# A change to a kernel

A Trainium2 kernel in raw Bass. Each change is traced through the code before it is run; then its result is given, and at the end why.

## The inputs

The reference program's inputs, by name, type and shape:

~~~text
x: float32 [32, 256, 256]
adj: float32 [256, 256]
L0_gnn_w3_w: float32 [256, 512]
L0_gnn_w3_b: float32 [256]
L0_gnn_u3_w: float32 [256, 256]
L0_gnn_u3_b: float32 [256]
L0_gnn_w4_w: float32 [256, 512]
L0_gnn_w4_b: float32 [256]
L0_gnn_w5_w: float32 [256, 512]
L0_gnn_w5_b: float32 [256]
L0_gnn_u5_w: float32 [256, 256]
L0_gnn_u5_b: float32 [256]
L1_gnn_Wq: float32 [256, 256]
L1_gnn_Wk: float32 [256, 256]
L1_gnn_Wv: float32 [256, 256]
L2_gnn_weight: float32 [256, 256]
L2_gnn_bias: float32 [256]
L3_gnn_weight: float32 [256, 256]
L3_gnn_bias: float32 [256]
~~~

## The kernel

This version passes the check below. Parts that the changes do not touch are left out, as marked.

~~~python
from contextlib import ExitStack
import concourse.bass as bass
from concourse import mybir
P = 128
F32 = mybir.dt.float32
F32R = mybir.dt.float32r
ALU = mybir.AluOpType
ACT = mybir.ActivationFunctionType
AX = mybir.AxisListType
EPS = 1e-5
TINY = 1.1754944e-38
class Split:
    def __init__(self, hi, lo):
        self.hi, self.lo = hi, lo
class State:
    def __init__(self, sb, sem, name, full, by_graph):
        self.feat = sb(f"{name}_feat", full)
        self.feat_hi, self.feat_lo = sb(f"{name}_feat_hi", full, F32R), sb(f"{name}_feat_lo", full, F32R)
        self.node_hi, self.node_lo = sb(f"{name}_node_hi", by_graph, F32R), sb(f"{name}_node_lo", by_graph, F32R)
        self.s_feat = sem(f"{name}_s_feat")
        self.s_feat_hi, self.s_feat_lo = sem(f"{name}_s_feat_hi"), sem(f"{name}_s_feat_lo")
        self.s_turned = sem(f"{name}_s_turned")
        self.s_node_hi, self.s_node_lo = sem(f"{name}_s_node_hi"), sem(f"{name}_s_node_lo")
class Lane:
    def __init__(self, sb, psum, sem, name, state, full):
        self.state = state
        self.ps0, self.ps1 = psum(f"{name}_ps0", full), psum(f"{name}_ps1", full)
        self.a_hi, self.a_lo = sb(f"{name}_a_hi", full, F32R), sb(f"{name}_a_lo", full, F32R)
        self.gate = sb(f"{name}_gate", full)
        self.rh_hi, self.rh_lo = sb(f"{name}_rh_hi", full, F32R), sb(f"{name}_rh_lo", full, F32R)
        self.z = sb(f"{name}_z", full)
        self.kept = sb(f"{name}_kept", full)
        self.cand = sb(f"{name}_cand", full)
        self.s_mixed = sem("{}_s_mixed".format(name))
        self.s_a_hi = sem("{}_s_a_hi".format(name))
        self.s_a_lo = sem("{}_s_a_lo".format(name))
        self.s_base = sem("{}_s_base".format(name))
        self.s_reset = sem("{}_s_reset".format(name))
        self.s_r = sem("{}_s_r".format(name))
        self.s_rh = sem("{}_s_rh".format(name))
        self.s_rh_hi = sem("{}_s_rh_hi".format(name))
        self.s_rh_lo = sem("{}_s_rh_lo".format(name))
        self.s_update = sem("{}_s_update".format(name))
        self.s_z = sem("{}_s_z".format(name))
        self.s_kept = sem("{}_s_kept".format(name))
        self.s_cand = sem("{}_s_cand".format(name))
# ... lines 47 to 58 stand in the diff
        self.y_hi, self.y_lo = per_graph(lane.rh_hi), per_graph(lane.rh_lo)
        self.v_hi, self.v_lo = v
        self.rel, self.rel_sq = per_graph(lane.gate), per_graph(lane.z)
        self.rel_hi, self.rel_lo = rel_split
        self.sq_sum = sq_sum
        G, N = sq_sum.shape[1:]
        C = N // P
        self.stats = sb(name + "_stats", [P, G, C, 6])
        self.moments = sb(name + "_moments", [P, G, C, 2])
# ... lines 68 to 86 stand in the diff
        self.s_v = sem(name + "_layer_v")
        self.s_v_hi = sem(name + "_layer_v_hi")
        self.s_v_lo = sem(name + "_layer_v_lo")
        self.s_rel = sem(name + "_layer_rel")
        self.s_masked = sem(name + "_layer_masked")
        self.s_rel_hi = sem(name + "_layer_rel_hi")
        self.s_rel_lo = sem(name + "_layer_rel_lo")
        self.s_rel_sq = sem(name + "_layer_rel_sq")
# ... lines 95 to 106 left out
def build(nc, x, adj, w3_w, w3_b, u3_w, u3_b, w4_w, w4_b, w5_w, w5_b, u5_w, u5_b, wq, wk, wv,
          l2_w, l2_b, l3_w, l3_b, out):
    B, N, D = x.shape
    C = N // P
    G = 2
    T = G * N
    PAIRS = B // G
    assert N == D and C == 2 and T == 512
    LAST = PAIRS - 1
    x_pairs = x.rearrange("(q g) (c p) d -> q p g c d", g=G, p=P)
    x_turnable = x.rearrange("b n d -> (b n) d").rearrange("(t r k) (c q i) -> t q k c r i", r=T // 32, k=32, q=4,
                                                            i=32)
    out_pairs = out.rearrange("(q g) (c p) d -> q p g c d", g=G, p=P)
    with ExitStack() as ctx:
        def sb(name, shape, dt=F32):
            return ctx.enter_context(nc.sbuf_tensor(name, shape, dt))
        def sem(name):
            return ctx.enter_context(nc.semaphore(name))
# ... lines 125 to 133 left out
        wvT = split_matrix("wvT")
        wqk = split_matrix("wqk")
        w2s = split_matrix("w2s")
        w3s = split_matrix("w3s")
        ident = sb("ident", [P, P])
        adj_nat = sb("adj_nat", [P, C, N])
# ... lines 140 to 146 left out
        bias_out = sb("bias_out", [P, 2, C, D])
        deg = sb("deg", [P, C])
        deg_floor = sb("deg_floor", [P, C])
# ... lines 150 to 155 stand in the diff
        state_b = State(sb, sem, "hb", [P, C, T], [P, G, C, D])
        front = Lane(sb, psum, sem, "f", state_f, [P, C, T])
        back = Lane(sb, psum, sem, "b", state_b, [P, C, T])
        def per_graph(t):
# ... lines 160 to 182 stand in the diff
        s_stored = sem("s_stored")
        s_load = {n: sem("s_load_" + n) for n in ("adj", "u3", "w4", "w3", "w5", "u5", "qk", "v", "l23", "bias", "bias_out")}
        s_consts, s_bias, s_halves = sem("s_consts"), sem("s_bias"), sem("s_halves")
# ... lines 186 to 191 stand in the diff
            return 8 * q + 2 * j + g + 1
        def conv(q, j, g=1):
            return 4 * q + 2 * j + g + 1
        prepared = [adjT, u3T, w4T, w34T, w5T, u5T, wvT, wqk, norm_adjT]
        def prep_bank(i):
            ps = (back.ps0, back.ps1)[i // 2 % 2]
            return ps[:, i % 2, :].rearrange("p (c n) -> p c n", c=C)
        def later(n):
            return not (isinstance(n, int) and n == 0)
        block = ctx.enter_context(nc.Block())
        @block.sync
        def _(sp):
            def rows(w):
                return w.rearrange("(c p) d -> p c d", p=P)
            sp.dma_start(adj_nat[:], rows(adj)).then_inc(s_load["adj"], 16)
            sp.dma_start(x_front[:], x_pairs[0]).then_inc(s_x_front, 16)
            sp.dma_start(u3_nat, rows(u3_w)).then_inc(s_load["u3"], 16)
            sp.dma_start(w4_nat, rows(w4_w)).then_inc(s_load["w4"], 16)
            sp.dma_start(w3_nat, rows(w3_w)).then_inc(s_load["w3"], 16)
            sp.dma_start(w5_nat, rows(w5_w)).then_inc(s_load["w5"], 16)
            sp.dma_start(u5_nat, rows(u5_w)).then_inc(s_load["u5"], 16)
            sp.dma_start(wv_nat, rows(wv)).then_inc(s_load["v"], 16)
            sp.dma_start(wq_nat, rows(wq)).then_inc(s_load["qk"], 16)
            sp.dma_start(wk_nat, rows(wk)).then_inc(s_load["qk"], 16)
            sp.dma_start(w2_nat, rows(l2_w)).then_inc(s_load["l23"], 16)
            sp.dma_start(w3s_nat, rows(l3_w)).then_inc(s_load["l23"], 16)
            def load_front(p):
                if not later(p - 1):
                    sp.wait_ge(s_in_turned, upto(0))
                sp.wait_ge(state_f.s_node_lo, upto(2 * p - 2))
                sp.dma_start(x_front[:], x_pairs[p]).then_inc(s_x_front, 16)
            def load_blocks(p):
                if later(p - 1):
                    sp.wait_ge(state_f.s_feat, upto(2 * p - 2))
# ... lines 226 to 246 stand in the diff
        @block.gpsimd
        def _(pool):
            pool.memset(ident[:], 0.0).then_inc(s_consts, 1)
# ... lines 250 to 253 left out
            pool.affine_select(out=ident[:], in_=ident[:], compare_op=ALU.not_equal, fill=1.0, base=0,
                               pattern=[[-1, P]], channel_multiplier=1).then_inc(s_consts, 1)
            def inverse_std(Y, q, j, g):
                pool.wait_ge(Y.s_moments, ln(q, j, g))
# ... lines 258 to 263 stand in the diff
            def body(q):
# ... lines 265 to 305 left out
        def _(pe):
            def product(bank, stationary, moving, start=True, stop=True):
                terms = [(s, m) for (sh, sl), (mh, ml) in zip(stationary, moving)
                         for s, m in ((sh, mh), (sh, ml), (sl, mh))]
                for i, (s, m) in enumerate(terms):
                    last = pe.matmul(bank, s, m, start=start and i == 0, stop=stop and i == len(terms) - 1,
                                     skip_group_check=True)
                return last
            def columns(m, k):
                return [(m.hi[:, c, k * P:(k + 1) * P], m.lo[:, c, k * P:(k + 1) * P]) for c in range(C)]
            def whole(m):
                return [(m.hi[:, c, :], m.lo[:, c, :]) for c in range(C)]
            def graph_columns(hi, lo, g, k):
                return [(hi[:, g, c, k * P:(k + 1) * P], lo[:, g, c, k * P:(k + 1) * P]) for c in range(C)]
            def graph_whole(hi, lo, g):
                return [(hi[:, g, c, :], lo[:, g, c, :]) for c in range(C)]
            def turn_matrix(i, src):
                bank = prep_bank(i)
                for k in range(C):
                    for c in range(C):
                        last = pe.transpose(bank[:, k, c * P:(c + 1) * P], src[:, c, k * P:(k + 1) * P], ident[:])
                last.then_inc(s_prep, 1)
            def query_key_matrix():
                bank = prep_bank(7)
                for k in range(C):
                    for c in range(C):
                        last = pe.matmul(bank[:, k, :], wq_nat[:, c, k * P:(k + 1) * P], wk_nat[:, c, :],
                                         start=c == 0, stop=c == C - 1)
                last.then_inc(s_prep, 1)
            def turn_first(k):
                pe.wait_ge(s_x_front, 16)
                for g in range(G):
                    for c in range(C):
                        last = pe.transpose(front.ps0[:, k, g * N + c * P:g * N + (c + 1) * P],
                                            x_front[:, g, c, k * P:(k + 1) * P], ident[:])
                last.then_inc(s_in_turned, 1)
            def mix(L, n, k, pair=None):
                S = L.state
# ... lines 344 to 348 left out
                for g in range(G):
                    last = product(L.ps1[:, k, g * N:(g + 1) * N],
                                   graph_columns(S.node_hi, S.node_lo, g, k), whole(adjT))
                last.then_inc(L.s_mixed, 1)
            def base(L, n, k, pair=None):
                S = L.state
# ... lines 355 to 366 left out
            def update(L, n, k):
                pe.wait_ge(L.s_r, upto(n, k))
                product(L.ps0[:, k], columns(w34T, k), mixed(L), start=False).then_inc(L.s_update, 1)
            def candidate_mixed(L, n, k):
                pe.wait_ge(L.s_a_lo, upto(n))
                product(L.ps1[:, k], columns(w5T, k), mixed(L), stop=False)
            def candidate_reset(L, n, k):
                pe.wait_ge(L.s_rh_lo, upto(n))
                product(L.ps1[:, k], columns(u5T, k), [(L.rh_hi[:, c], L.rh_lo[:, c]) for c in range(C)],
                        start=False).then_inc(L.s_cand, 1)
            def turn(ps1, g, feat, done):
                for c in range(C):
                    for k in range(C):
                        last = pe.transpose(ps1[:, g, c * D + k * P:c * D + (k + 1) * P],
                                            feat[:, k, g * N + c * P:g * N + (c + 1) * P], ident[:])
                last.then_inc(done, 1)
# ... lines 383 to 412 stand in the diff
                pe.wait_ge(Y.s_v_lo, upto(q, g))
                pe.wait_ge(Y.s_sq_sum, upto(q, g))
                for c in range(C):
                    last = pe.matmul(Y.ps1[:, g, 2 * c:2 * c + 2], Y.sq_sum[:, g, c * P:(c + 1) * P], ones[:],
                                     start=True, stop=True, skip_group_check=True)
                last.then_inc(Y.s_norm, 1)
            def attend(Y, q, g):
                pe.wait_ge(Y.s_v_lo, upto(q, g))
                pe.wait_ge(Y.s_rel_lo, upto(q, g))
                for c in range(C):
                    last = product(Y.ps0[:, g, c * D:(c + 1) * D], graph_columns(Y.rel_hi, Y.rel_lo, g, c),
                                   graph_whole(Y.v_hi, Y.v_lo, g), start=c == 0)
                last.then_inc(Y.s_attended, 1)
            def mix_nodes(Y, q, j, g):
                pe.wait_ge(Y.s_x_lo, conv(q, j, g))
                if j == 0:
                    pe.wait_ge(Y.s_norm_sq, upto(q, g))
                for k in range(C):
                    last = product(Y.ps1[:, g, k * N:(k + 1) * N], graph_columns(Y.x_hi, Y.x_lo, g, k),
                                   whole((adjT, norm_adjT)[j]))
                last.then_inc(Y.s_ax, 1)
            def convolve(Y, q, j, g):
                pe.wait_ge(Y.s_filled, conv(q, j, g))
                pe.wait_ge(Y.s_ax_lo, conv(q, j, g))
                for c in range(C):
                    last = product(Y.ps0[:, g, c * D:(c + 1) * D], graph_columns(Y.y_hi, Y.y_lo, g, c),
                                   whole((w2s, w3s)[j]), start=False)
                last.then_inc(Y.s_conv, 1)
            def body(p, q):
# ... lines 442 to 455 left out
                candidate_reset(back, q, 1)
# ... lines 457 to 470 stand in the diff
                relate(main, q, 0)
# ... lines 472 to 503 left out
            def finish():
# ... lines 505 to 544 left out
                base(front, 2 * LAST + 2, 0)
# ... lines 546 to 573 stand in the diff
                relate(main, LAST - 1, 1)
                attend(main, LAST - 1, 0)
                keys(last_pair, 0, 1)
# ... lines 577 to 619 left out
            pe.wait_ge(s_load["u5"], 16)
            turn_matrix(5, u5_nat)
# ... lines 622 to 628 left out
                candidate_mixed(front, 0, k)
# ... lines 630 to 638 stand in the diff
            for k in range(C):
# ... lines 640 to 652 left out
            for g in range(G):
# ... lines 654 to 660 left out
        def _(act):
            def copy(dst, src):
                return act.activation(dst, src, ACT.Copy)
# ... lines 664 to 690 left out
            def update_gate(L, n, k):
                act.wait_ge(L.s_update, upto(n, k))
                act.activation(L.z[:, k], L.ps0[:, k], ACT.Sigmoid, bias=bias_z[:, k:k + 1]).then_inc(L.s_z, 1)
            def candidate(L, n, k):
                act.wait_ge(L.s_cand, upto(n, k))
                act.activation(L.cand[:, k], L.ps1[:, k], ACT.Tanh, bias=bias_c[:, k:k + 1]).then_inc(L.s_tanh, 1)
            def feat_hi(S, v, k):
                act.wait_ge(S.s_feat, upto(v, k))
                if S is state_b and later(v):
                    act.wait_ge(back.s_base, upto(v - 1))
                copy(S.feat_hi[:, k], S.feat[:, k]).then_inc(S.s_feat_hi, 1)
            def node_hi(S, v, g, turned):
                act.wait_ge(S.s_turned, turned)
                if S is state_b and later(v):
                    act.wait_ge(back.s_mixed, upto(v - 1))
                copy(S.node_hi[:, g].rearrange("p c d -> p (c d)"), front.ps1[:, g]).then_inc(S.s_node_hi, 1)
# ... lines 707 to 714 stand in the diff
                graph_hi(Y.v_hi, Y.ps1[:, g], Y.s_v, upto(q, g), g, Y.s_v_hi)
            def relation_hi(Y, q, g):
                act.wait_ge(Y.s_masked, upto(q, g))
# ... lines 718 to 724 stand in the diff
            def conv_ax_hi(Y, q, j, g):
                graph_hi(Y.y_hi, Y.ps1[:, g], Y.s_ax, conv(q, j, g), g, Y.s_ax_hi)
            def body(p, q):
# ... lines 728 to 743 left out
                reset_gate(front, 2 * p, 0)
# ... lines 745 to 753 stand in the diff
                feat_hi(state_f, 2 * p + 1, 0)
# ... lines 755 to 759 left out
                feat_hi(state_f, 2 * p + 1, 1)
# ... lines 761 to 787 left out
            def finish():
# ... lines 789 to 823 left out
                feat_hi(state_f, 2 * LAST + 2, 0)
                candidate(front, 2 * LAST + 1, 1)
                feat_hi(state_f, 2 * LAST + 2, 1)
# ... lines 827 to 831 left out
                    a_hi(front, 2 * LAST + 2, k)
# ... lines 833 to 854 stand in the diff
                relation_squares(main, LAST - 1, 1)
# ... lines 856 to 924 left out
        def _(dve):
            def full(t):
                return t.bitcast(F32)
            def prep_lo(i, src):
                dve.wait_ge(s_prep_hi, i + 1)
                m = (prepared + [w2s, w3s])[i]
                dve.tensor_tensor(m.lo[:], src, full(m.hi[:]), ALU.subtract).then_inc(s_prep_lo, 1)
            def sum_halves(w, name):
                dve.wait_ge(s_load[name], 16)
                dve.tensor_tensor(w[:, :, 0:D], w[:, :, 0:D], w[:, :, D:2 * D], ALU.add).then_inc(s_halves, 1)
            def update_minus_reset():
# ... lines 936 to 941 stand in the diff
            def reset_h(L, n, k):
                dve.wait_ge(L.state.s_feat, upto(n, k))
                dve.wait_ge(L.s_r, upto(n, k))
                dve.tensor_tensor(L.gate[:, k], L.gate[:, k], L.state.feat[:, k], ALU.mult).then_inc(L.s_rh, 1)
            def rh_lo(L, n, k):
                dve.wait_ge(L.s_rh_hi, upto(n, k))
                dve.tensor_tensor(L.rh_lo[:, k], L.gate[:, k], full(L.rh_hi[:, k]), ALU.subtract).then_inc(L.s_rh_lo, 1)
            def keep(L, n, k):
                dve.wait_ge(L.state.s_feat, upto(n, k))
                dve.wait_ge(L.s_z, upto(n, k))
                dve.scalar_tensor_tensor(L.kept[:, k], L.z[:, k], 1.0, L.state.feat[:, k], ALU.subtract,
                                         ALU.mult).then_inc(L.s_kept, 1)
            def candidate_part(L, n, k):
                dve.wait_ge(L.s_tanh, upto(n, k))
                dve.tensor_tensor(L.cand[:, k], L.z[:, k], L.cand[:, k], ALU.mult).then_inc(L.s_zc, 1)
            def new_h(L, n, k, dst, done):
# ... lines 958 to 963 stand in the diff
                new_h(front, 2 * p + 1, k, state_b.feat, state_b.s_feat)
            def feat_lo(S, v, k):
                dve.wait_ge(S.s_feat_hi, upto(v, k))
                dve.tensor_tensor(S.feat_lo[:, k], S.feat[:, k], full(S.feat_hi[:, k]),
                                  ALU.subtract).then_inc(S.s_feat_lo, 1)
            def node_lo(S, v, g):
                dve.wait_ge(S.s_node_hi, upto(v, g))
                dve.tensor_tensor(S.node_lo[:, g], front.ps1[:, g].rearrange("p (c d) -> p c d", c=C),
                                  full(S.node_hi[:, g]), ALU.subtract).then_inc(S.s_node_lo, 1)
            def input_nodes_lo(p, g):
                dve.wait_ge(state_f.s_node_hi, upto(2 * p, g))
                dve.tensor_tensor(state_f.node_lo[:, g], x_front[:, g], full(state_f.node_hi[:, g]),
                                  ALU.subtract).then_inc(state_f.s_node_lo, 1)
            def turn_blocks(p, k):
                dve.wait_ge(s_x_blocks, 64 * p)
                dve.transpose(state_f.feat[:, k], x_blocks[:, k]).then_inc(state_f.s_feat, 1)
# ... lines 980 to 989 stand in the diff
                    last = dve.bn_stats(Y.stats[:, g, c], layer_sum(Y, j, g, c))
                last.then_inc(Y.s_stats, 1)
            def moments_of(Y, q, j, g):
                dve.wait_ge(Y.s_stats, ln(q, j, g))
                dve.memset(Y.pad[:, g:g + 1], 0.0)
                for c in range(C):
                    last = dve.bn_aggr(Y.moments[:, g, c], Y.stats[:, g, c])
                last.then_inc(Y.s_moments, 1)
            def normalise(Y, q, j, g):
                dve.wait_ge(Y.s_rstd, ln(q, j, g))
                dst = Y.result if j == 3 else Y.normed
                if j == 3 and later(q):
                    dve.wait_ge(s_stored, 16 * q)
                for c in range(C):
                    last = dve.tensor_scalar(dst[:, g, c], layer_sum(Y, j, g, c), Y.moments[:, g, c, 0:1],
                                             Y.rstd[:, g, c:c + 1], ALU.subtract, ALU.mult)
# ... lines 1006 to 1020 stand in the diff
                dve.wait_ge(Y.s_normed, ln(q, j + 1, g))
                dve.tensor_tensor(graph_bank(Y.ps0, g), Y.normed[:, g], bias_out[:, j], ALU.add).then_inc(Y.s_filled, 1)
# ... lines 1023 to 1037 stand in the diff
                dve.wait_ge(Y.s_rel_sq, upto(q, g))
                dve.tensor_tensor(Y.sq_sum[:, g], Y.rel_sq[:, g, 0], Y.rel_sq[:, g, 1], ALU.add).then_inc(Y.s_sq_sum, 1)
            def norms(Y, q, g):
                dve.wait_ge(Y.s_norm, upto(q, g))
                dve.tensor_copy(Y.norm_sq[:, g], Y.ps1[:, g, 0:2 * C:2]).then_inc(Y.s_norm_sq, 1)
            def conv_x_lo(Y, q, j, g):
                graph_lo(Y.x_lo, Y.x_hi, Y.normed[:, g], Y.s_x_hi, conv(q, j, g), g, Y.s_x_lo)
            def conv_ax_lo(Y, q, j, g):
                graph_lo(Y.y_lo, Y.y_hi, graph_bank(Y.ps1, g), Y.s_ax_hi, conv(q, j, g), g, Y.s_ax_lo)
            def body(p, q):
# ... lines 1048 to 1052 left out
                    input_nodes_lo(p, k)
                reset_h(back, q, 0)
# ... lines 1055 to 1094 stand in the diff
                mask(main, q, 1)
# ... lines 1096 to 1101 left out
                feat_lo(state_f, 2 * p + 1, 1)
# ... lines 1103 to 1151 left out
            def finish():
# ... lines 1153 to 1164 left out
                a_lo(back, LAST - 1, 1)
                rh_lo(front, 2 * LAST, 1)
# ... lines 1167 to 1175 stand in the diff
                node_lo(state_f, 2 * LAST + 1, 1)
                for k in range(2):
                    reset_h(back, LAST - 1, k)
                for k in range(2):
# ... lines 1180 to 1185 stand in the diff
                    rh_lo(front, 2 * LAST + 1, k)
                rh_lo(back, LAST - 1, 1)
                keep(front, 2 * LAST + 1, 0)
                candidate_part(front, 2 * LAST + 1, 0)
                new_h(front, 2 * LAST + 1, 0, state_f.feat, state_f.s_feat)
# ... lines 1191 to 1193 left out
                new_h(front, 2 * LAST + 1, 1, state_f.feat, state_f.s_feat)
                for k in range(2):
                    feat_lo(state_f, 2 * LAST + 2, k)
# ... lines 1197 to 1210 stand in the diff
                reset_h(front, 2 * LAST + 2, 0)
                moments_of(main, LAST - 1, 0, 1)
# ... lines 1213 to 1237 stand in the diff
                keys_lo(main, LAST - 1, 1)
                keys_lo(last_pair, 0, 0)
                relation_lo(main, LAST - 1, 0)
# ... lines 1241 to 1247 stand in the diff
                relation_lo(last_pair, 0, 0)
                sum_attended(main, LAST - 1, 0)
# ... lines 1250 to 1333 left out
            dve.wait_ge(s_load["bias"], 16 * 5)
            dve.tensor_tensor(bias_z[:], bias_in[:, 0], bias_in[:, 1], ALU.add).then_inc(s_bias, 1)
            dve.tensor_tensor(bias_r[:], bias_in[:, 2], bias_in[:, 1], ALU.add).then_inc(s_bias, 1)
            dve.tensor_tensor(bias_c[:], bias_in[:, 3], bias_in[:, 4], ALU.add).then_inc(s_bias, 1)
# ... lines 1338 to 1345 left out
            for k in range(C):
# ... lines 1347 to 1352 stand in the diff
            dve.tensor_scalar(deg_pos[:], deg[:], 0.0, None, ALU.is_gt).then_inc(s_deg, 1)
            dve.wait_ge(s_deg, 3)
            dve.wait_ge(s_deg_pow, 1)
            dve.tensor_tensor(deg_inv[:], deg_pow[:], deg_pos[:], ALU.mult).then_inc(s_deg, 1)
# ... lines 1357 to 1363 stand in the diff
                node_lo(state_f, 1, g)
            dve.wait_ge(s_deg, 4)
            for c in range(C):
                last = dve.tensor_scalar(adj_rows[:, c], adj_nat[:, c], deg_inv[:, c:c + 1], None, ALU.mult)
            last.then_inc(s_rows, 1)
# ... lines 1369 to 1376 left out
            dve.wait_ge(s_prep, 9)
            for c in range(C):
                last = dve.tensor_scalar(norm_full[:, c], prep_bank(8)[:, c], deg_inv[:, c:c + 1], None, ALU.mult)
# ... lines 1380 to 1413 left out
~~~

## The check

Each version is built for the chip and then run in the instruction-level simulator with its race detector on. The run must end, and the outputs must be finite and agree with the reference within bounds. A version can fail by a data race, a semaphore race, a deadlock, NaN or inf, wrong values, a read of memory that it has not written, or a refusal by the build. The simulator fills memory that was never written with NaN and refuses most reads of bytes that still belong to an earlier tile.

## Change 1, to the kernel above

~~~diff
--- before.py
+++ after.py
@@ -47,12 +47,14 @@
         self.s_tanh = sem("{}_s_tanh".format(name))
         self.s_zc = sem("{}_s_zc".format(name))
 class Layers:
-    def __init__(self, sb, sem, name, lane, per_graph, x, s_x, x_before, summed, normed, result, v, rel_split,
-                 sq_sum):
+    def __init__(self, sb, sem, name, lane, per_graph, input_t, s_input_t, pair_before, sum_split, normed, result, v,
+                 rel_split, sq_sum):
         self.ps0, self.ps1 = lane.ps0, lane.ps1
-        self.x, self.s_x, self.x_before = x, s_x, x_before
-        self.h3 = lane.cand
-        self.summed = summed
+        self.input_t, self.s_input_t, self.pair_before = input_t, s_input_t, pair_before
+        self.kept = lane.kept
+        self.zc, self.s_zc = lane.cand, lane.s_zc
+        self.sum_t = lane.cand
+        self.sum_hi, self.sum_lo = sum_split
         self.normed = normed
         self.result = result
         self.x_hi, self.x_lo = per_graph(lane.a_hi), per_graph(lane.a_lo)
@@ -68,19 +70,23 @@
         self.pad = sb(name + "_pad", [P, G])
         self.var_eps = sb(name + "_var_eps", [P, G, C])
         self.rstd = sb(name + "_rstd", [P, G, C])
+        self.inv_var = sb(name + "_inv_var", [P, G, C])
+        self.std = sb(name + "_std", [P, G, C])
         self.norm_sq = sb(name + "_norm_sq", [P, G, C])
         self.norm_inv = sb(name + "_norm_inv", [P, G, C])
-        self.s_h3 = sem(name + "_layer_h3")
-        self.s_h3_turned = sem(name + "_layer_h3_turned")
+        self.s_residual = sem(name + "_layer_residual")
+        self.s_sum_t = sem(name + "_layer_sum_t")
+        self.s_sum_hi = sem(name + "_layer_sum_hi")
+        self.s_sum_lo = sem(name + "_layer_sum_lo")
+        self.s_sum_turned = sem(name + "_layer_sum_turned")
+        self.s_inv_var = sem(name + "_layer_inv_var")
+        self.s_std = sem(name + "_layer_std")
         self.s_sum = sem(name + "_layer_sum")
         self.s_stats = sem(name + "_layer_stats")
         self.s_moments = sem(name + "_layer_moments")
         self.s_var = sem(name + "_layer_var")
         self.s_rstd = sem(name + "_layer_rstd")
         self.s_normed = sem(name + "_layer_normed")
-        self.s_x1_turned = sem(name + "_layer_x1_turned")
-        self.s_x1_hi = sem(name + "_layer_x1_hi")
-        self.s_x1_lo = sem(name + "_layer_x1_lo")
         self.s_y = sem(name + "_layer_y")
         self.s_y_hi = sem(name + "_layer_y_hi")
         self.s_y_lo = sem(name + "_layer_y_lo")
@@ -150,6 +156,8 @@
         deg_pos = sb("deg_pos", [P, C])
         deg_pow = sb("deg_pow", [P, C])
         deg_inv = sb("deg_inv", [P, C])
+        row_sum = sb("row_sum", [P, 3, C])
+        row_mean = sb("row_mean", [P, 3, C])
         def psum(name, shape):
             return ctx.enter_context(nc.psum_tensor(name, shape, F32))
         state_f = State(sb, sem, "hf", [P, C, T], [P, G, C, D])
@@ -160,23 +168,24 @@
             return t[:].rearrange("p c (k n) -> p c k n", k=C)
         w3s_in = sb("w3s_in", [P, C, D])
         x_front = sb("x_front", [P, G, C, D])
-        x_back = sb("x_back", [P, G, C, D])
         x_blocks = sb("x_blocks", [P, C, T])
-        s_x_front, s_x_back, s_x_blocks = sem("s_x_front"), sem("s_x_back"), sem("s_x_blocks")
+        input_t = sb("input_t", [P, C, T])
+        s_x_front, s_x_blocks, s_input_t = sem("s_x_front"), sem("s_x_blocks"), sem("s_input_t")
         def nodes(name, dt=F32):
             return sb(name, [P, G, C, D], dt)
-        main = Layers(sb, sem, "b", back, per_graph, x_back, s_x_back, 0,
-                      nodes("summed"), nodes("normed"), nodes("result"),
+        main = Layers(sb, sem, "b", back, per_graph, input_t, s_input_t, 0,
+                      (sb("sum_hi", [P, C, T], F32R), sb("sum_lo", [P, C, T], F32R)), nodes("normed"), nodes("result"),
                       (nodes("v_hi", F32R), nodes("v_lo", F32R)), (nodes("rel_hi", F32R), nodes("rel_lo", F32R)),
                       sb("sq_sum", [P, G, N]))
-        last_pair = Layers(sb, sem, "f", front, per_graph, x_front, s_x_front, LAST,
-                           per_graph(front.kept), per_graph(state_f.feat), per_graph(front.gate),
+        last_pair = Layers(sb, sem, "f", front, per_graph, x_front[:].rearrange("p g c d -> p g (c d)"), s_input_t, LAST,
+                           (state_b.feat_hi, state_b.feat_lo), per_graph(state_f.feat), per_graph(front.gate),
                            (per_graph(state_f.feat_hi), per_graph(state_f.feat_lo)), (state_f.node_hi, state_f.node_lo),
                            front.cand[:, 0, :].rearrange("p (g n) -> p g n", g=G))
         w3_nat, w4_nat, w5_nat = back.gate[:], back.z[:], back.kept[:]
         flat = lambda t: t[:].rearrange("p g c d -> p (g c) d")
-        u3_nat, u5_nat = flat(x_back)[:, 0:C], flat(x_back)[:, C:2 * C]
-        wq_nat, wk_nat = flat(main.summed)[:, 0:C], flat(main.summed)[:, C:2 * C]
+        halves = lambda t: (t[:, 0].rearrange("p (c d) -> p c d", c=C), t[:, 1].rearrange("p (c d) -> p c d", c=C))
+        u3_nat, u5_nat = halves(back.cand)
+        wq_nat, wk_nat = halves(state_b.feat)
         wv_nat, w2_nat = flat(main.normed)[:, 0:C], flat(main.normed)[:, C:2 * C]
         w3s_nat = w3s_in[:]
         adj_rows, norm_full = flat(main.result)[:, 0:C], flat(main.result)[:, C:2 * C]
@@ -186,6 +195,7 @@
         s_deg, s_deg_pow, s_rows, s_norm_full = sem("s_deg"), sem("s_deg_pow"), sem("s_rows"), sem("s_norm_full")
         s_prep, s_prep_hi, s_prep_lo = sem("s_prep"), sem("s_prep_hi"), sem("s_prep_lo")
         s_in_turned = sem("s_in_turned")
+        s_row_sum, s_row_mean, s_centred = sem("s_row_sum"), sem("s_row_mean"), sem("s_centred")
         def upto(n, k=1):
             return 2 * n + k + 1
         def ln(q, j, g):
@@ -226,21 +236,27 @@
                 for b in range(4):
                     sp.dma_start(x_blocks[32 * b:32 * b + 32].rearrange("k c (r i) -> k c r i", i=32),
                                  x_turnable[p, b]).then_inc(s_x_blocks, 16)
-            def load_back(q):
-                sp.wait_ge(main.s_sum, conv(q - 1, 0, 1))
-                sp.dma_start(x_back[:], x_pairs[q]).then_inc(s_x_back, 16)
+            def keep_input(p):
+                sp.wait_ge(state_f.s_feat, upto(2 * p))
+                if later(p):
+                    sp.wait_ge(main.s_residual, upto(p - 1))
+                sp.dma_start(input_t[:], state_f.feat[:]).then_inc(s_input_t, 16)
+            def keep_last_input():
+                sp.wait_ge(state_f.s_feat, upto(2 * LAST))
+                sp.wait_ge(state_f.s_node_lo, upto(2 * LAST))
+                sp.dma_start(last_pair.input_t, state_f.feat[:]).then_inc(s_input_t, 16)
             def store(Y, q):
                 sp.wait_ge(Y.s_normed, ln(q, 3, 1))
-                sp.dma_start(out_pairs[q + Y.x_before], Y.result[:]).then_inc(s_stored, 16)
+                sp.dma_start(out_pairs[q + Y.pair_before], Y.result[:]).then_inc(s_stored, 16)
             load_front(1)
             load_blocks(1)
-            sp.wait_ge(s_prep, 6)
-            sp.dma_start(x_back[:], x_pairs[0]).then_inc(s_x_back, 16)
+            keep_input(0)
             with sp.Fori(1, LAST) as p:
                 load_front(p + 1)
                 load_blocks(p + 1)
-                load_back(p)
+                keep_input(p)
                 store(main, p - 1)
+            keep_last_input()
             store(main, LAST - 1)
             store(last_pair, 0)
             sp.wait_ge(s_stored, 16 * PAIRS)
@@ -258,6 +274,10 @@
                 pool.tensor_tensor(Y.var_eps[:, g], Y.moments[:, g, :, 1], eps[:], ALU.add).then_inc(Y.s_var, 1)
                 pool.wait_ge(Y.s_var, ln(q, j, g))
                 pool.tensor_tensor(Y.rstd[:, g], Y.var_eps[:, g], neg_half[:], ALU.pow).then_inc(Y.s_rstd, 1)
+                if j == 0:
+                    pool.wait_ge(Y.s_rstd, ln(q, 0, g))
+                    pool.tensor_tensor(Y.inv_var[:, g], Y.rstd[:, g], Y.rstd[:, g], ALU.mult).then_inc(Y.s_inv_var, 1)
+                    pool.tensor_tensor(Y.std[:, g], Y.var_eps[:, g], Y.rstd[:, g], ALU.mult).then_inc(Y.s_std, 1)
             def inverse_norm(Y, q, g):
                 pool.wait_ge(Y.s_norm_sq, upto(q, g))
                 pool.tensor_tensor(Y.norm_inv[:, g], Y.norm_sq[:, g], neg_half[:], ALU.pow).then_inc(Y.s_norm_inv, 1)
@@ -383,30 +403,29 @@
             def turn_h(S, v, g):
                 pe.wait_ge(S.s_feat, upto(v))
                 turn(front.ps1, g, S.feat, S.s_turned)
-            def turn_h3(Y, q, g):
-                pe.wait_ge(Y.s_h3, upto(q))
-                turn(Y.ps1, g, Y.h3, Y.s_h3_turned)
-            def turn_x1(Y, q, g):
-                pe.wait_ge(Y.s_normed, ln(q, 0, g))
+            def turn_sum(Y, q, g):
+                pe.wait_ge(Y.s_sum_t, upto(q))
+                turn(Y.ps1, g, Y.sum_t, Y.s_sum_turned)
+            def sum_whole(Y, g):
+                return [(Y.sum_hi[:, c, g * N:(g + 1) * N], Y.sum_lo[:, c, g * N:(g + 1) * N]) for c in range(C)]
+            def sum_columns(Y, g, k):
+                at = g * N + k * P
+                return [(Y.sum_hi[:, c, at:at + P], Y.sum_lo[:, c, at:at + P]) for c in range(C)]
+            def keys(Y, q, g):
+                pe.wait_ge(Y.s_sum_lo, upto(q))
                 for k in range(C):
-                    for c in range(C):
-                        last = pe.transpose(Y.ps1[:, g, k * N + c * P:k * N + (c + 1) * P],
-                                            Y.normed[:, g, c, k * P:(k + 1) * P], ident[:])
-                last.then_inc(Y.s_x1_turned, 1)
-            def keys(Y, q, g):
-                pe.wait_ge(Y.s_x1_lo, upto(q, g))
-                for k in range(C):
-                    last = product(Y.ps0[:, g, k * N:(k + 1) * N], columns(wqk, k), graph_whole(Y.x_hi, Y.x_lo, g))
+                    last = product(Y.ps0[:, g, k * N:(k + 1) * N], columns(wqk, k), sum_whole(Y, g))
                 last.then_inc(Y.s_y, 1)
             def values(Y, q, g):
-                pe.wait_ge(Y.s_x1_lo, upto(q, g))
+                pe.wait_ge(Y.s_sum_lo, upto(q))
+                pe.wait_ge(Y.s_normed, ln(q, 0, g))
                 for c in range(C):
-                    last = product(Y.ps1[:, g, c * D:(c + 1) * D], graph_columns(Y.x_hi, Y.x_lo, g, c), whole(wvT))
+                    last = product(Y.ps1[:, g, c * D:(c + 1) * D], sum_columns(Y, g, c), whole(wvT))
                 last.then_inc(Y.s_v, 1)
             def relate(Y, q, g):
                 pe.wait_ge(Y.s_y_lo, upto(q, g))
                 for c in range(C):
-                    last = product(Y.ps0[:, g, c * N:(c + 1) * N], graph_columns(Y.x_hi, Y.x_lo, g, c),
+                    last = product(Y.ps0[:, g, c * N:(c + 1) * N], sum_columns(Y, g, c),
                                    graph_whole(Y.y_hi, Y.y_lo, g))
                 last.then_inc(Y.s_rel, 1)
             def sum_squares(Y, q, g):
@@ -457,14 +476,12 @@
                 reset(front, 2 * p, 0)
                 base(front, 2 * p, 1, p)
                 for k in range(2):
-                    turn_h3(main, q, k)
+                    turn_sum(main, q, k)
                 update(front, 2 * p, 0)
                 reset(front, 2 * p, 1)
                 candidate_mixed(front, 2 * p, 0)
                 update(front, 2 * p, 1)
-                turn_x1(main, q, 0)
                 candidate_mixed(front, 2 * p, 1)
-                turn_x1(main, q, 1)
                 keys(main, q, 0)
                 candidate_reset(front, 2 * p, 0)
                 keys(main, q, 1)
@@ -546,28 +563,24 @@
                 for k in range(2):
                     mix(front, 2 * LAST + 2, k)
                 for k in range(2):
-                    turn_h3(main, LAST - 1, k)
+                    turn_sum(main, LAST - 1, k)
                 base(front, 2 * LAST + 2, 1)
                 for k in range(2):
                     reset(front, 2 * LAST + 2, k)
                 candidate_mixed(front, 2 * LAST + 2, 1)
                 update(front, 2 * LAST + 2, 0)
-                turn_x1(main, LAST - 1, 0)
                 candidate_mixed(front, 2 * LAST + 2, 0)
                 update(front, 2 * LAST + 2, 1)
-                turn_x1(main, LAST - 1, 1)
                 for k in range(2):
                     candidate_reset(front, 2 * LAST + 2, k)
                 keys(main, LAST - 1, 0)
                 values(main, LAST - 1, 0)
-                turn_h3(last_pair, 0, 0)
+                turn_sum(last_pair, 0, 0)
                 relate(main, LAST - 1, 0)
-                turn_h3(last_pair, 0, 1)
+                turn_sum(last_pair, 0, 1)
                 values(main, LAST - 1, 1)
-                turn_x1(last_pair, 0, 0)
                 keys(main, LAST - 1, 1)
                 keys(last_pair, 0, 0)
-                turn_x1(last_pair, 0, 1)
                 values(last_pair, 0, 0)
                 relate(last_pair, 0, 0)
                 sum_squares(main, LAST - 1, 0)
@@ -630,9 +643,8 @@
             pe.wait_ge(s_prep_lo, 6)
             for k in range(C):
                 candidate_reset(front, 0, k)
-            pe.wait_ge(s_load["v"], 16)
+            pe.wait_ge(s_centred, 3)
             turn_matrix(6, wv_nat)
-            pe.wait_ge(s_load["qk"], 32)
             query_key_matrix()
             for g in range(G):
                 turn_h(state_f, 1, g)
@@ -707,8 +719,9 @@
             def graph_hi(dst, src, ready, count, g, done):
                 act.wait_ge(ready, count)
                 copy(dst[:, g].rearrange("p c n -> p (c n)"), src).then_inc(done, 1)
-            def x1_hi(Y, q, g):
-                graph_hi(Y.x_hi, Y.ps1[:, g], Y.s_x1_turned, upto(q, g), g, Y.s_x1_hi)
+            def sum_hi(Y, q, k):
+                act.wait_ge(Y.s_sum_t, upto(q, k))
+                copy(Y.sum_hi[:, k], Y.sum_t[:, k]).then_inc(Y.s_sum_hi, 1)
             def keys_hi(Y, q, g):
                 graph_hi(Y.y_hi, Y.ps0[:, g], Y.s_y, upto(q, g), g, Y.s_y_hi)
             def values_hi(Y, q, g):
@@ -718,7 +731,10 @@
                 copy(Y.rel_hi[:, g], Y.rel[:, g]).then_inc(Y.s_rel_hi, 1)
             def relation_squares(Y, q, g):
                 act.wait_ge(Y.s_masked, upto(q, g))
-                act.activation(Y.rel_sq[:, g], Y.rel[:, g], ACT.Square).then_inc(Y.s_rel_sq, 1)
+                act.wait_ge(Y.s_std, upto(q, g))
+                for c in range(C):
+                    last = act.activation(Y.rel_sq[:, g, c], Y.rel[:, g, c], ACT.Square, scale=Y.std[:, g, c:c + 1])
+                last.then_inc(Y.s_rel_sq, 1)
             def conv_x_hi(Y, q, j, g):
                 act.wait_ge(Y.s_normed, ln(q, j + 1, g))
                 copy(Y.x_hi[:, g], Y.normed[:, g]).then_inc(Y.s_x_hi, 1)
@@ -745,9 +761,9 @@
                 rh_hi(front, 2 * p, 0)
                 update_gate(front, 2 * p, 0)
                 reset_gate(front, 2 * p, 1)
-                x1_hi(main, q, 0)
+                sum_hi(main, q, 0)
                 rh_hi(front, 2 * p, 1)
-                x1_hi(main, q, 1)
+                sum_hi(main, q, 1)
                 update_gate(front, 2 * p, 1)
                 keys_hi(main, q, 0)
                 candidate(front, 2 * p, 0)
@@ -833,22 +849,22 @@
                 reset_gate(front, 2 * LAST + 2, 0)
                 rh_hi(front, 2 * LAST + 2, 0)
                 reset_gate(front, 2 * LAST + 2, 1)
-                x1_hi(main, LAST - 1, 0)
+                sum_hi(main, LAST - 1, 0)
                 update_gate(front, 2 * LAST + 2, 0)
                 rh_hi(front, 2 * LAST + 2, 1)
                 update_gate(front, 2 * LAST + 2, 1)
-                x1_hi(main, LAST - 1, 1)
+                sum_hi(main, LAST - 1, 1)
                 for k in range(2):
                     candidate(front, 2 * LAST + 2, k)
                 keys_hi(main, LAST - 1, 0)
                 values_hi(main, LAST - 1, 0)
                 relation_hi(main, LAST - 1, 0)
-                x1_hi(last_pair, 0, 0)
+                sum_hi(last_pair, 0, 0)
                 relation_squares(main, LAST - 1, 0)
                 values_hi(main, LAST - 1, 1)
                 keys_hi(main, LAST - 1, 1)
                 keys_hi(last_pair, 0, 0)
-                x1_hi(last_pair, 0, 1)
+                sum_hi(last_pair, 0, 1)
                 values_hi(last_pair, 0, 0)
                 relation_squares(last_pair, 0, 0)
                 relation_hi(last_pair, 0, 0)
@@ -936,6 +952,19 @@
                 dve.wait_ge(s_halves, 2)
                 dve.tensor_tensor(w3_nat[:, :, 0:D], w3_nat[:, :, 0:D], w4_nat[:, :, 0:D],
                                   ALU.subtract).then_inc(s_halves, 1)
+            def centre():
+                dve.wait_ge(s_load["v"], 16)
+                dve.wait_ge(s_load["qk"], 32)
+                three = (wq_nat, wk_nat, wv_nat)
+                for i, w in enumerate(three):
+                    dve.tensor_reduce(row_sum[:, i], w, AX.X, ALU.add).then_inc(s_row_sum, 1)
+                dve.wait_ge(s_row_sum, 3)
+                dve.tensor_scalar(row_mean[:], row_sum[:], 1.0 / D, None, ALU.mult).then_inc(s_row_mean, 1)
+                dve.wait_ge(s_row_mean, 1)
+                for i, w in enumerate(three):
+                    for c in range(C):
+                        last = dve.tensor_scalar(w[:, c], w[:, c], row_mean[:, i, c:c + 1], None, ALU.subtract)
+                    last.then_inc(s_centred, 1)
             def a_lo(L, n, k):
                 dve.wait_ge(L.s_a_hi, upto(n, k))
                 dve.tensor_tensor(L.a_lo[:, k], L.ps1[:, k], full(L.a_hi[:, k]), ALU.subtract).then_inc(L.s_a_lo, 1)
@@ -958,6 +987,17 @@
                 dve.wait_ge(L.s_kept, upto(n, k))
                 dve.wait_ge(L.s_zc, upto(n, k))
                 dve.tensor_tensor(dst[:, k], L.cand[:, k], L.kept[:, k], ALU.subtract).then_inc(done, 1)
+            def first_h(p, k):
+                dve.wait_ge(s_input_t, 16 * p + 16)
+                new_h(front, 2 * p, k, state_f.feat, state_f.s_feat)
+            def residual(Y, L, q, n, k):
+                dve.wait_ge(L.s_kept, upto(n, k))
+                dve.wait_ge(Y.s_input_t, 16 * (q + Y.pair_before) + 16)
+                dve.tensor_tensor(Y.kept[:, k], Y.kept[:, k], Y.input_t[:, k], ALU.subtract).then_inc(Y.s_residual, 1)
+            def new_sum(Y, q, n, k):
+                dve.wait_ge(Y.s_residual, upto(q, k))
+                dve.wait_ge(Y.s_zc, upto(n, k))
+                dve.tensor_tensor(Y.sum_t[:, k], Y.zc[:, k], Y.kept[:, k], ALU.subtract).then_inc(Y.s_sum_t, 1)
             def hand_over_h(p, k):
                 if later(p):
                     dve.wait_ge(back.s_kept, upto(p - 1, k))
@@ -980,10 +1020,14 @@
             def input_lo(p, k):
                 feat_lo(state_f, 2 * p, k)
             def layer_sum(Y, j, g, c):
-                return Y.summed[:, g, c] if j < 2 else Y.ps0[:, g, c * D:(c + 1) * D]
+                if j == 1:
+                    return Y.normed[:, g, c]
+                return (Y.ps1 if j == 0 else Y.ps0)[:, g, c * D:(c + 1) * D]
             def stats_of(Y, q, j, g):
-                if j < 2:
-                    dve.wait_ge(Y.s_sum, 4 * q + 2 * j + g + 1)
+                if j == 0:
+                    dve.wait_ge(Y.s_sum_turned, upto(q, g))
+                elif j == 1:
+                    dve.wait_ge(Y.s_sum, upto(q, g))
                 else:
                     dve.wait_ge(Y.s_conv, conv(q, j - 2, g))
                 for c in range(C):
@@ -1006,15 +1050,11 @@
                 last.then_inc(Y.s_normed, 1)
             def graph_bank(ps, g):
                 return ps[:, g].rearrange("p (c d) -> p c d", c=C)
-            def sum_gnn(Y, q, g):
-                dve.wait_ge(Y.s_x, 16 * (q + Y.x_before) + 16)
-                dve.wait_ge(Y.s_h3_turned, upto(q, g))
-                dve.tensor_tensor(Y.summed[:, g], graph_bank(Y.ps1, g), Y.x[:, g], ALU.add).then_inc(Y.s_sum, 1)
             def sum_attended(Y, q, g):
                 dve.wait_ge(Y.s_norm_inv, upto(q, g))
                 dve.wait_ge(Y.s_attended, upto(q, g))
                 for c in range(C):
-                    last = dve.scalar_tensor_tensor(Y.summed[:, g, c], Y.ps0[:, g, c * D:(c + 1) * D],
+                    last = dve.scalar_tensor_tensor(Y.normed[:, g, c], Y.ps0[:, g, c * D:(c + 1) * D],
                                                     Y.norm_inv[:, g, c:c + 1], Y.normed[:, g, c], ALU.mult, ALU.add)
                 last.then_inc(Y.s_sum, 1)
             def fill(Y, q, j, g):
@@ -1023,15 +1063,20 @@
             def graph_lo(lo, hi, src, ready, count, g, done):
                 dve.wait_ge(ready, count)
                 dve.tensor_tensor(lo[:, g], src, full(hi[:, g]), ALU.subtract).then_inc(done, 1)
-            def x1_lo(Y, q, g):
-                graph_lo(Y.x_lo, Y.x_hi, graph_bank(Y.ps1, g), Y.s_x1_hi, upto(q, g), g, Y.s_x1_lo)
+            def sum_lo(Y, q, k):
+                dve.wait_ge(Y.s_sum_hi, upto(q, k))
+                dve.tensor_tensor(Y.sum_lo[:, k], Y.sum_t[:, k], full(Y.sum_hi[:, k]), ALU.subtract).then_inc(Y.s_sum_lo, 1)
             def keys_lo(Y, q, g):
                 graph_lo(Y.y_lo, Y.y_hi, graph_bank(Y.ps0, g), Y.s_y_hi, upto(q, g), g, Y.s_y_lo)
             def values_lo(Y, q, g):
                 graph_lo(Y.v_lo, Y.v_hi, graph_bank(Y.ps1, g), Y.s_v_hi, upto(q, g), g, Y.s_v_lo)
             def mask(Y, q, g):
                 dve.wait_ge(Y.s_rel, upto(q, g))
-                dve.tensor_tensor(Y.rel[:, g], graph_bank(Y.ps0, g), adj_nat[:], ALU.mult).then_inc(Y.s_masked, 1)
+                dve.wait_ge(Y.s_inv_var, upto(q, g))
+                for c in range(C):
+                    last = dve.scalar_tensor_tensor(Y.rel[:, g, c], Y.ps0[:, g, c * N:(c + 1) * N],
+                                                    Y.inv_var[:, g, c:c + 1], adj_nat[:, c], ALU.mult, ALU.mult)
+                last.then_inc(Y.s_masked, 1)
             def relation_lo(Y, q, g):
                 graph_lo(Y.rel_lo, Y.rel_hi, Y.rel[:, g], Y.s_rel_hi, upto(q, g), g, Y.s_rel_lo)
             def squares_sum(Y, q, g):
@@ -1055,40 +1100,40 @@
                 a_lo(front, 2 * p, 0)
                 rh_lo(back, q, 0)
                 keep(back, q, 0)
+                residual(main, back, q, q, 0)
                 input_lo(p, 0)
                 reset_h(back, q, 1)
                 input_lo(p, 1)
                 rh_lo(back, q, 1)
                 candidate_part(back, q, 0)
                 a_lo(front, 2 * p, 1)
-                new_h(back, q, 0, main.h3, main.s_h3)
+                new_sum(main, q, q, 0)
                 keep(back, q, 1)
+                residual(main, back, q, q, 1)
                 candidate_part(back, q, 1)
-                new_h(back, q, 1, main.h3, main.s_h3)
+                new_sum(main, q, q, 1)
                 reset_h(front, 2 * p, 0)
-                sum_gnn(main, q, 0)
                 stats_of(main, q, 0, 0)
                 moments_of(main, q, 0, 0)
-                sum_gnn(main, q, 1)
                 stats_of(main, q, 0, 1)
                 rh_lo(front, 2 * p, 0)
                 moments_of(main, q, 0, 1)
                 reset_h(front, 2 * p, 1)
                 for k in range(2):
                     normalise(main, q, 0, k)
-                x1_lo(main, q, 0)
+                sum_lo(main, q, 0)
                 rh_lo(front, 2 * p, 1)
-                x1_lo(main, q, 1)
+                sum_lo(main, q, 1)
                 for k in range(2):
                     keep(front, 2 * p, k)
                 keys_lo(main, q, 0)
                 candidate_part(front, 2 * p, 0)
-                new_h(front, 2 * p, 0, state_f.feat, state_f.s_feat)
+                first_h(p, 0)
                 mask(main, q, 0)
                 feat_lo(state_f, 2 * p + 1, 0)
                 keys_lo(main, q, 1)
                 candidate_part(front, 2 * p, 1)
-                new_h(front, 2 * p, 1, state_f.feat, state_f.s_feat)
+                first_h(p, 1)
                 squares_sum(main, q, 0)
                 values_lo(main, q, 0)
                 relation_lo(main, q, 0)
@@ -1167,9 +1212,9 @@
                 for k in range(2):
                     keep(front, 2 * LAST, k)
                 candidate_part(front, 2 * LAST, 0)
-                new_h(front, 2 * LAST, 0, state_f.feat, state_f.s_feat)
+                first_h(LAST, 0)
                 candidate_part(front, 2 * LAST, 1)
-                new_h(front, 2 * LAST, 1, state_f.feat, state_f.s_feat)
+                first_h(LAST, 1)
                 feat_lo(state_f, 2 * LAST + 1, 0)
                 node_lo(state_f, 2 * LAST + 1, 0)
                 feat_lo(state_f, 2 * LAST + 1, 1)
@@ -1180,6 +1225,7 @@
                     a_lo(front, 2 * LAST + 1, k)
                 reset_h(front, 2 * LAST + 1, 0)
                 keep(back, LAST - 1, 0)
+                residual(main, back, LAST - 1, LAST - 1, 0)
                 rh_lo(back, LAST - 1, 0)
                 reset_h(front, 2 * LAST + 1, 1)
                 for k in range(2):
@@ -1197,14 +1243,13 @@
                 for k in range(2):
                     node_lo(state_f, 2 * LAST + 2, k)
                 keep(back, LAST - 1, 1)
+                residual(main, back, LAST - 1, LAST - 1, 1)
                 candidate_part(back, LAST - 1, 1)
                 for k in range(2):
-                    new_h(back, LAST - 1, k, main.h3, main.s_h3)
+                    new_sum(main, LAST - 1, LAST - 1, k)
                 a_lo(front, 2 * LAST + 2, 0)
-                sum_gnn(main, LAST - 1, 0)
                 a_lo(front, 2 * LAST + 2, 1)
                 stats_of(main, LAST - 1, 0, 0)
-                sum_gnn(main, LAST - 1, 1)
                 moments_of(main, LAST - 1, 0, 0)
                 normalise(main, LAST - 1, 0, 0)
                 stats_of(main, LAST - 1, 0, 1)
@@ -1213,25 +1258,25 @@
                 reset_h(front, 2 * LAST + 2, 1)
                 normalise(main, LAST - 1, 0, 1)
                 rh_lo(front, 2 * LAST + 2, 0)
-                x1_lo(main, LAST - 1, 0)
+                sum_lo(main, LAST - 1, 0)
                 rh_lo(front, 2 * LAST + 2, 1)
                 keep(front, 2 * LAST + 2, 0)
-                x1_lo(main, LAST - 1, 1)
+                residual(last_pair, front, 0, 2 * LAST + 2, 0)
+                sum_lo(main, LAST - 1, 1)
                 keep(front, 2 * LAST + 2, 1)
+                residual(last_pair, front, 0, 2 * LAST + 2, 1)
                 candidate_part(front, 2 * LAST + 2, 0)
-                new_h(front, 2 * LAST + 2, 0, last_pair.h3, last_pair.s_h3)
+                new_sum(last_pair, 0, 2 * LAST + 2, 0)
                 candidate_part(front, 2 * LAST + 2, 1)
-                new_h(front, 2 * LAST + 2, 1, last_pair.h3, last_pair.s_h3)
+                new_sum(last_pair, 0, 2 * LAST + 2, 1)
                 keys_lo(main, LAST - 1, 0)
-                sum_gnn(last_pair, 0, 0)
                 stats_of(last_pair, 0, 0, 0)
                 moments_of(last_pair, 0, 0, 0)
                 mask(main, LAST - 1, 0)
-                sum_gnn(last_pair, 0, 1)
                 normalise(last_pair, 0, 0, 0)
                 stats_of(last_pair, 0, 0, 1)
                 moments_of(last_pair, 0, 0, 1)
-                x1_lo(last_pair, 0, 0)
+                sum_lo(last_pair, 0, 0)
                 values_lo(main, LAST - 1, 0)
                 normalise(last_pair, 0, 0, 1)
                 values_lo(main, LAST - 1, 1)
@@ -1241,7 +1286,7 @@
                 squares_sum(main, LAST - 1, 0)
                 values_lo(last_pair, 0, 0)
                 mask(last_pair, 0, 0)
-                x1_lo(last_pair, 0, 1)
+                sum_lo(last_pair, 0, 1)
                 norms(main, LAST - 1, 0)
                 squares_sum(last_pair, 0, 0)
                 mask(main, LAST - 1, 1)
@@ -1347,6 +1392,7 @@
                 reset_h(front, 0, k)
             for k in range(C):
                 rh_lo(front, 0, k)
+            centre()
             dve.tensor_reduce(deg[:], adj_nat[:], AX.X, ALU.add).then_inc(s_deg, 1)
             dve.wait_ge(s_deg, 1)
             dve.tensor_scalar(deg_floor[:], deg[:], TINY, None, ALU.max).then_inc(s_deg, 1)
@@ -1357,7 +1403,7 @@
             for k in range(C):
                 keep(front, 0, k)
                 candidate_part(front, 0, k)
-                new_h(front, 0, k, state_f.feat, state_f.s_feat)
+                first_h(0, k)
             for k in range(C):
                 feat_lo(state_f, 1, k)
             for g in range(G):
~~~

### Trace

1. Hunks in order.
 - Layers: new fields `input_t`, `kept`, `zc`, `sum_t = lane.cand`, `sum_hi/lo`; new `inv_var`, `std`; the x1 and h3 semaphores go.
 - build: `row_sum`, `row_mean` and `input_t` are added, `x_back` and `summed` removed. u3/u5 move into `back.cand`, wq/wk into `state_b.feat`; the last pair's sum split lies in `state_b.feat_hi/lo`.
 - sync: `keep_input` and `keep_last_input` replace `load_back` and the `s_prep` wait.
 - gpsimd: `inv_var`, `std`.
 - PE: `turn_sum`; `keys`, `values` and `relate` on transposed sums; `turn_x1` removed.
 - ACT: `sum_hi` by half k; `relation_squares` scaled.
 - DVE: `centre`, `first_h`, `residual`, `new_sum`, `sum_lo`, in-place `sum_attended`, scaled `mask`, new orders in body and finish.

2. Space. Per partition there are 37 tensors of 4096 B (10 state, 16 lane, 11 front/blocks/input/sum/normed/result/v/rel), 151,552. Eleven split matrices at 4096 B add 45,056, giving 196,608. `sq_sum` 2048, `ident` 512, `adj_nat` 2048, `w3s_in` 2048 and `bias_out` 4096 bring 207,360. The small tensors add about 600 B, about 1.2 KB if padded. The Trainium skill's SBUF page gives about 208 KiB usable, 212,992 B. The printed tensors fit; the omitted declarations are not counted exactly.

3. Algebra. Centring rows of W gives W(x-mean). Stored rel is raw·adj·rstd_n², and the values lack rstd_n, so `attend` yields the true result divided by rstd_m. `rel_sq` uses std_n·rstd_n² = rstd_n, so the norm is also the true norm divided by rstd_m. The factors cancel in `sum_attended`. Likewise `kept - input` followed by `zc - kept` is h + x. The values agree.

4. Does `centre` race? `s_row_sum` 3, then `s_row_mean` 1, then in-place writes that bring `s_centred` to 3, for which PE waits before `turn_matrix(6, wv_nat)` and `query_key_matrix()`. `hand_over_h(0, k)` later overwrites `state_b.feat`; it depends on `s_cand` of front step 1, issued on PE after `query_key_matrix`, and matmuls complete in program order. u3/u5 in `back.cand` are covered the same way by back's `s_cand`. No fault here.

5. `keep_input(p)`: p=0 waits `s_feat` 2, p=1 waits 6 and `s_residual` 2, and p=LAST-1 waits `s_residual` 2(LAST-1). `first_h(p)` waits `s_input_t` 16p+16 before replacing feat. In body p the residuals for q=p-1 precede `first_h(p, 0)`, so the sync engine is not starved. `keep_last_input` writes `x_front` after `s_node_lo` says its last reader finished, and needs no residual, which suits finish, where `residual(main, ..., LAST-1, ...)` follows `first_h(LAST, k)`. One transfer is in flight at a time, so the counts are unambiguous.

6. Gpsimd: `inv_var` and `std` wait on `s_rstd` at ln(q,0,g) and increment once per graph; `mask` and `relation_squares` wait at upto(q,g). `mask` has one PSUM input and an SBUF pointer scalar; ACT accepts a pointer scale. These operands are legal.

7. PSUM: `turn_sum` fills `ps1[:, g]`; `stats_of` and `normalise` read it; `values` overwrites after `s_normed` at ln(q,0,g). `keys` writes `ps0` after both sum halves, hence after the gates. No conflict appears.

8. Body order. Can `keys(main, q, 0)` be met? It waits `s_sum_lo` at upto(q) = 2q+2, both halves. ACT issues `sum_hi(main, q, 0)` and `(q, 1)` before `keys_hi(main, q, 0)`; DVE issues both `sum_lo` before `keys_lo(main, q, 0)`. For q=0 the count of 2 arrives first. Closed by those lines.

9. Finish, main pair: `sum_hi(main, LAST - 1, 1)` precedes `keys_hi`, and `sum_lo(main, LAST - 1, 1)` precedes `keys_lo(main, LAST - 1, 0)`. PE's `keys(main, LAST - 1, 0)` thus has 2·LAST to meet. Good.

10. Finish, last pair: are both halves split before the first `keys`? The halves were formerly graphs: `x1_hi(last_pair, 0, 0)` sufficed for `keys(last_pair, 0, 0)` because the wait was upto(q, g) = 1. Now the index is feature half k, and `keys` has `pe.wait_ge(Y.s_sum_lo, upto(q))`, which for q=0 is 2.
 - ACT order: `sum_hi(last_pair, 0, 0)`, `relation_squares(main, ...)`, `values_hi(main, ..., 1)`, `keys_hi(main, ..., 1)`, `keys_hi(last_pair, 0, 0)`, then `sum_hi(last_pair, 0, 1)`.
 - DVE order: `sum_lo(last_pair, 0, 0)`, ..., `keys_lo(last_pair, 0, 0)`, `relation_lo(main, LAST - 1, 0)`, ..., `mask(last_pair, 0, 0)`, then `sum_lo(last_pair, 0, 1)`.

11. Follow the values. After `sum_lo(last_pair, 0, 0)`, `s_sum_lo` of last_pair is 1. PE stops at `keys(last_pair, 0, 0)` needing 2. ACT stops at `keys_hi(last_pair, 0, 0)`, which waits `s_y` at 1, incremented only by that `keys`. DVE stops at `keys_lo(last_pair, 0, 0)`, which waits `s_y_hi` at 1 from ACT. The missing increment needs `sum_hi(last_pair, 0, 1)` behind ACT's stop and `sum_lo(last_pair, 0, 1)` behind DVE's stop.

12. Could another increment lift the count? Only `sum_lo` increments `s_sum_lo`, and main owns a separate semaphore by its name prefix. Both ACT and DVE queues are strict FIFO by the Trainium skill's TensorE page, so neither second half can overtake. The cycle holds on every schedule.

13. Remaining reuse: `sq_sum` of the last pair aliases `front.cand`, but its writer would follow `relate`, hence all sum readers. `state_b.feat_hi/lo` is last read by back's matmuls, before front's final `s_cand`. Neither fails earlier.

14. Weighing: races, legality and numerics close on the printed lines; the cycle in finish is certain once the last pair's keys are reached. The forecast is a run that stops there with PE, ACT and DVE all waiting.

Verdict before the run: it deadlocks (chance of passing: 3 in 100).

### Result

The version deadlocked.

~~~text
DeadlockException: Deadlock detected!
simulate(): machine quiescent with 48 timeline(s) still parked — deadlock:
  core 0 I-142: parked on SemWait { wait: SyncWait { sync_type: semaphore, id: 157, ant_name: Some("b_layer_normed"), wait_mode: sem_ge_imm, wait_value: Some(120), wait_reg: None }, receive_overhead_ns: 0 }
  core 0 I-2309: parked on SemWait { wait: SyncWait { sync_type: semaphore, id: 184, ant_name: Some("f_layer_sum_lo"), wait_mode: sem_ge_imm, wait_value: Some(2), wait_reg: None }, receive_overhead_ns: 29 }
  core 0 I-308: parked on SemWait { wait: SyncWait { sync_type: semaphore, id: 171, ant_name: Some("b_layer_norm_sq"), wait_mode: sem_ge_imm, wait_value: Some(29), wait_reg: None }, receive_overhead_ns: 35 }
~~~

## Trying a fix

Steps 10 and 11 found it. `f_layer_sum_lo` at 2 is PE in `keys(last_pair, 0, 0)`; `b_layer_norm_sq` at 29 (2·14 + 1) is gpsimd's `inverse_norm`, `b_layer_normed` at 120 sync's `store`, with LAST = 15, both downstream. ACT and DVE must split the second half before their keys calls.

~~~diff
--- before.py
+++ after.py
@@ -864,6 +864,6 @@
                 values_hi(main, LAST - 1, 1)
                 keys_hi(main, LAST - 1, 1)
+                sum_hi(last_pair, 0, 1)
                 keys_hi(last_pair, 0, 0)
-                sum_hi(last_pair, 0, 1)
                 values_hi(last_pair, 0, 0)
                 relation_squares(last_pair, 0, 0)
@@ -1282,4 +1282,5 @@
                 values_lo(main, LAST - 1, 1)
                 keys_lo(main, LAST - 1, 1)
+                sum_lo(last_pair, 0, 1)
                 keys_lo(last_pair, 0, 0)
                 relation_lo(main, LAST - 1, 0)
@@ -1287,5 +1288,4 @@
                 values_lo(last_pair, 0, 0)
                 mask(last_pair, 0, 0)
-                sum_lo(last_pair, 0, 1)
                 norms(main, LAST - 1, 0)
                 squares_sum(last_pair, 0, 0)
~~~

Both `new_sum(last_pair, ...)` calls already precede the moved lines, so `sum_hi` and then `sum_lo` can run and `s_sum_lo` reaches 2 before ACT or DVE waits for the keys. Counts and space stay as they were. The second half of `state_b.feat_hi/lo` is written earlier, yet after the back lane's last products. What remains is a fault that the stop hid in the end of finish, whose lines are partly left out. Chance of passing: 85 in 100.

The patched version passed the check.

The pass confirms that the cycle is gone and that it hid no second fault that the check reports; the patched version was not run on a chip. The ACT and DVE hunks were not tested apart. The patch cures the fault: on ACT and on DVE the second half now stands ahead of the call that depends on the `keys` product needing it. The try's words that `s_sum_lo` reaches 2 before ACT or DVE waits are too strong: ACT may already wait in `keys_hi(last_pair, 0, 0)` while DVE still runs `sum_lo(last_pair, 0, 1)`. It is enough that no needed increment stands behind such a wait. It gives up only the old place of that work after the keys calls. By the printed order, directly behind the first halves would also do.

## Why change 1 failed

A wait can be met only if no increment that it needs stands, in an in-order queue, behind an instruction that depends on that wait. The rule rests on the code's own counts and the strict FIFO of ACT and DVE. Before the change, `keys` waited per graph for `s_x1_lo`, so graph 0's split sufficed. The Trainium skill's debugging page lists unsatisfiable semaphore waits as a cause of hangs, so a chip would hang too (not run).

The trace in hindsight. The forecast was right. Steps 10 and 11 decided it and hold. The printed messages show the stops of PE, gpsimd and sync; those of ACT and DVE follow from the printed order of their calls. Recounted, the 207,360 bytes of step 2 and the counts of steps 5 and 9 hold as well. Step 2 takes the split matrices' shapes, and steps 4 and 13 part of the reuse order, from left-out lines. The patched version's pass settles, for the simulator, the doubts on algebra, space, PSUM reuse and aliases in that version.

To carry over. When a change makes a consumer's wait need more increments, as the split by feature half does here, check in every hand-ordered schedule, the epilogue included, that in each in-order queue every producer of those increments stands ahead of the first instruction that depends on the consumer, directly or through another engine's wait.
